# Double-buffering the sum tile of the Hadamard stage, moving the offset scratch into the operand buffer's space, and reordering Pool and TensorE work

A Trainium2 kernel in raw Bass, reviewed for correctness before it was run.

## The reference

~~~python
import numpy as np
import jax
import jax.numpy as jnp
def _softmax(x, axis=-1):
    return jax.nn.softmax(x, axis=axis)
def _gelu(x):
    return jax.nn.gelu(x, approximate=True)
def _silu(x):
    return jax.nn.silu(x)
def _sigmoid(x):
    return jax.nn.sigmoid(x)
def _layernorm(x, axis=-1, eps=1e-05):
    m = jnp.mean(x, axis=axis, keepdims=True)
    v = jnp.var(x, axis=axis, keepdims=True)
    return (x - m) / jnp.sqrt(v + eps)
def _scatter_add(tgt, idx, src, axis=0):
    return tgt.at[idx].add(src)
def _segment_sum(src, seg, n):
    return jax.ops.segment_sum(src, seg, n)
kernel_name = 'mk_conv_preact_d2_conv_nchw768_r2_e7c208'
def setup_inputs(seed: int=0):
    np.random.seed(seed)
    _w = jnp.asarray
    def _rec_inputs():
        import jax
        import jax.numpy as jnp
        _gk = jax.random.key(seed)
        x = -4.65e-05 + 0.9999 * jax.random.normal(jax.random.fold_in(_gk, 1), (16, 384, 32, 32), jnp.float32)
        return x
    x = _rec_inputs()
    def _L0_conv_setup():
        import jax, jax.numpy as jnp
        from jax import lax
        import numpy as np
        H = W = 32
        SCALE = 64.0
        STRIDE = 16
        CHAN_PER_POS = 16
        KSIZE = 3
        SIGMA = 0.5
        BATCH = 16
        def _init_offset_grid():
            offs = []
            n = 3
            for ih in range(-n, n + 1):
                for iw in range(-n, n + 1):
                    if ih == 0 and iw == 0:
                        continue
                    offs.append([iw * STRIDE / SCALE, ih * STRIDE / SCALE])
            return np.array(offs, dtype=np.float32)
        def _displace(x, offset):
            B, C, h, w = x.shape
            F_off = offset.shape[0]
            bind = C // F_off
            off_px = offset * SCALE
            off_int = lax.stop_gradient(jnp.round(off_px))
            sub = off_px - off_int
            dx = jnp.repeat(off_int[:, 0].astype(jnp.int32), bind)
            dy = jnp.repeat(off_int[:, 1].astype(jnp.int32), bind)
            iy = jnp.arange(h)[None, :] - dy[:, None]
            ix = jnp.arange(w)[None, :] - dx[:, None]
            vy = (iy >= 0) & (iy < h)
            vx = (ix >= 0) & (ix < w)
            iyc = jnp.clip(iy, 0, h - 1)
            ixc = jnp.clip(ix, 0, w - 1)
            ch = jnp.arange(C)
            shifted = x[:, ch[:, None, None], iyc[:, :, None], ixc[:, None, :]]
            mask = (vy[:, :, None] & vx[:, None, :]).astype(x.dtype)
            shifted = shifted * mask[None]
            r = jnp.arange(KSIZE, dtype=x.dtype) - KSIZE // 2
            fx = r[None, :]
            fy = r[:, None]
            kx = fx[None] + sub[:, 0][:, None, None]
            ky = fy[None] + sub[:, 1][:, None, None]
            kern = jnp.exp(-(kx * kx + ky * ky) / (2.0 * SIGMA * SIGMA))
            kern = kern / kern.sum(axis=(1, 2), keepdims=True)
            kern_c = jnp.repeat(kern, bind, axis=0)
            out = lax.conv_general_dilated(shifted, kern_c[:, None, :, :], window_strides=(1, 1), padding='SAME', feature_group_count=C, dimension_numbers=('NCHW', 'OIHW', 'NCHW'))
            return out
        key = jax.random.key(seed)
        k1, k2 = jax.random.split(key)
        C = 48 * CHAN_PER_POS
        x = jax.random.normal(k1, (BATCH, C, H, W), dtype=jnp.float32)
        offset = jnp.asarray(_init_offset_grid()) + 0.01 * jax.random.normal(k2, (48, 2), dtype=jnp.float32)
        return {'x': x, 'offset': offset}
    _L0_conv_all = _L0_conv_setup()
    _L0_conv_in = {k: v for k, v in _L0_conv_all.items() if k in ('offset',)}
    del _L0_conv_all
    def _L1_conv_setup():
        import math
        import jax, jax.numpy as jnp
        import numpy as np
        DIM = 384
        TARGET_DIM = 512
        def _hadamard_matrix(n: int) -> np.ndarray:
            H = np.array([[1.0]], dtype=np.float32)
            while H.shape[0] < n:
                H = np.block([[H, H], [H, -H]])
            return H / math.sqrt(n)
        _H = jnp.asarray(_hadamard_matrix(TARGET_DIM))
        key = jax.random.key(seed)
        x = jax.random.normal(key, (16, 384, 56, 56), dtype=jnp.float32)
        return {'x': x}
    _L1_conv_all = _L1_conv_setup()
    _L1_conv_in = {k: v for k, v in _L1_conv_all.items() if k in ()}
    del _L1_conv_all
    return {'x': x, 'L0_conv_offset': _L0_conv_in['offset']}
def reference(x, L0_conv_offset):
    import jax
    import jax.numpy as jnp
    def _L0_conv_ref(x, offset):
        import jax, jax.numpy as jnp
        from jax import lax
        import numpy as np
        H = W = 32
        SCALE = 64.0
        STRIDE = 16
        CHAN_PER_POS = 16
        KSIZE = 3
        SIGMA = 0.5
        BATCH = 16
        def _init_offset_grid():
            offs = []
            n = 3
            for ih in range(-n, n + 1):
                for iw in range(-n, n + 1):
                    if ih == 0 and iw == 0:
                        continue
                    offs.append([iw * STRIDE / SCALE, ih * STRIDE / SCALE])
            return np.array(offs, dtype=np.float32)
        def _displace(x, offset):
            B, C, h, w = x.shape
            F_off = offset.shape[0]
            bind = C // F_off
            off_px = offset * SCALE
            off_int = lax.stop_gradient(jnp.round(off_px))
            sub = off_px - off_int
            dx = jnp.repeat(off_int[:, 0].astype(jnp.int32), bind)
            dy = jnp.repeat(off_int[:, 1].astype(jnp.int32), bind)
            iy = jnp.arange(h)[None, :] - dy[:, None]
            ix = jnp.arange(w)[None, :] - dx[:, None]
            vy = (iy >= 0) & (iy < h)
            vx = (ix >= 0) & (ix < w)
            iyc = jnp.clip(iy, 0, h - 1)
            ixc = jnp.clip(ix, 0, w - 1)
            ch = jnp.arange(C)
            shifted = x[:, ch[:, None, None], iyc[:, :, None], ixc[:, None, :]]
            mask = (vy[:, :, None] & vx[:, None, :]).astype(x.dtype)
            shifted = shifted * mask[None]
            r = jnp.arange(KSIZE, dtype=x.dtype) - KSIZE // 2
            fx = r[None, :]
            fy = r[:, None]
            kx = fx[None] + sub[:, 0][:, None, None]
            ky = fy[None] + sub[:, 1][:, None, None]
            kern = jnp.exp(-(kx * kx + ky * ky) / (2.0 * SIGMA * SIGMA))
            kern = kern / kern.sum(axis=(1, 2), keepdims=True)
            kern_c = jnp.repeat(kern, bind, axis=0)
            out = lax.conv_general_dilated(shifted, kern_c[:, None, :, :], window_strides=(1, 1), padding='SAME', feature_group_count=C, dimension_numbers=('NCHW', 'OIHW', 'NCHW'))
            return out
        return _displace(x, offset)
    def _L1_conv_ref(x):
        import math
        import jax, jax.numpy as jnp
        import numpy as np
        DIM = 384
        TARGET_DIM = 512
        def _hadamard_matrix(n: int) -> np.ndarray:
            H = np.array([[1.0]], dtype=np.float32)
            while H.shape[0] < n:
                H = np.block([[H, H], [H, -H]])
            return H / math.sqrt(n)
        _H = jnp.asarray(_hadamard_matrix(TARGET_DIM))
        B, C, Hs, Ws = x.shape
        xr = jnp.transpose(x, (0, 2, 3, 1)).reshape(-1, DIM)
        xp = jnp.pad(xr, ((0, 0), (0, TARGET_DIM - DIM)))
        y = xp @ _H.astype(x.dtype)
        y = y[:, :DIM]
        y = y.reshape(B, Hs, Ws, C)
        return jnp.transpose(y, (0, 3, 1, 2))
    def _gn(v, G=32, eps=1e-05):
        B_, C_, H_, W_ = v.shape
        g = v.reshape(B_, G, C_ // G, H_, W_)
        m = jnp.mean(g, axis=(2, 3, 4), keepdims=True)
        s = jnp.var(g, axis=(2, 3, 4), keepdims=True)
        return ((g - m) / jnp.sqrt(s + eps)).reshape(v.shape)
    def _ln_c(v, eps=1e-06):
        m = jnp.mean(v, axis=1, keepdims=True)
        s = jnp.var(v, axis=1, keepdims=True)
        return (v - m) / jnp.sqrt(s + eps)
    def _ln_t(v, eps=1e-05):
        m = jnp.mean(v, axis=-1, keepdims=True)
        s = jnp.var(v, axis=-1, keepdims=True)
        return (v - m) / jnp.sqrt(s + eps)
    def _to_tokens(v):
        B_, C_, H_, W_ = v.shape
        return v.reshape(B_, C_, H_ * W_).transpose(0, 2, 1)
    def _from_tokens(t, like):
        B_, C_, H_, W_ = like.shape
        return t.transpose(0, 2, 1).reshape(B_, C_, H_, W_)
    x = x + _L0_conv_ref(_gn(x), L0_conv_offset)
    x = x + _L1_conv_ref(_gn(x))
    return x
_drawn_inputs = setup_inputs
def setup_inputs(seed=0):
    import zlib
    import numpy as np
    out = dict(_drawn_inputs(seed))
    spreads = {}
    factors = {}
    for name, (base, spread) in spreads.items():
        noise = np.random.default_rng([zlib.crc32(name.encode()), seed]).standard_normal(out[name].shape)
        drawn = base * np.exp(spread * noise) if base else spread * noise
        out[name] = jnp.asarray(drawn.astype(out[name].dtype))
    for name, factor in factors.items():
        out[name] = (out[name] * factor).astype(out[name].dtype)
    return out
~~~

## The kernel before

This version passed the check below.

~~~python
import numpy as np
import concourse.bass as bass
from concourse import mybir
from contextlib import ExitStack
FP32 = mybir.dt.float32
FP16 = mybir.dt.float16
INT32 = mybir.dt.int32
ALU = mybir.AluOpType
ACT = mybir.ActivationFunctionType
AX = mybir.AxisListType
BATCH, CHANNELS, HEIGHT, WIDTH = 16, 384, 32, 32
PIXELS = HEIGHT * WIDTH
OFFSETS = 48
BIND = CHANNELS // OFFSETS
PX_SCALE = 64.0
CT = CHANNELS // 128
GROUP = CHANNELS // 32
EPS = 1e-5
TARGET = 512
ROUND = 12582912.0
FAR = 31.5
HALF_SCALE = 256.0
RING = 12
EXTRA = BATCH - RING
DEEP = 3
FAST = 9
TAPS_X, TAPS_Y = WIDTH, 6
MORE_LINKS = 33
CHUNKS = 8
LATE_PATCH = {4: (0, 1), 5: (2,), 6: (3,), 7: (4, 5)}
SUM_PAIRS = [(a, b) for a in range(CT) for b in range(CT) if abs(a - b) <= 1]
CLUSTER = 8
CLUSTERS = OFFSETS // CLUSTER
SP_CLUSTERS, ACT_CLUSTERS = (0, 1, 2), (5, 4, 3)
POOL_LOW = range(3, BATCH, 2)
G_IOTA, G_DX, G_DY, G_NEAR = 0, 48, 83, 92
G_ROW = G_NEAR + 44
G_COL = G_ROW + CHUNKS
G_EYE = G_COL + 1
G_SUM = G_EYE + 128
G_END = G_SUM + 128 * len(SUM_PAIRS)
def geometry_constants():
    g = np.zeros((128, G_END), np.float32)
    p = np.arange(128)
    yi, xi = p // WIDTH, p % WIDTH
    g[:, G_IOTA:G_IOTA + OFFSETS] = np.arange(OFFSETS)
    g[:, G_DX:G_DX + 32] = xi[:, None] - np.arange(32)[None]
    g[:, G_DX + 32:G_DX + 35] = [-1, 0, 1]
    g[:, G_DY:G_DY + 6] = yi[:, None] - np.arange(6)[None] + 1
    g[:, G_DY + 6:G_DY + 9] = [-1, 0, 1]
    g[:, G_NEAR:G_NEAR + 44] = np.abs(g[:, G_DX:G_DX + 44]) <= 1
    g[:, G_ROW:G_ROW + CHUNKS] = 4 * np.arange(CHUNKS)[None] + yi[:, None]
    g[:, G_COL] = xi
    g[:, G_EYE:G_EYE + 128] = np.eye(128)
    for n, (a, b) in enumerate(SUM_PAIRS):
        g[:, G_SUM + 128 * n:G_SUM + 128 * (n + 1)] = (128 * b + p[:, None]) // GROUP == (128 * a + p[None]) // GROUP
    return g
def hadamard_constants():
    h = np.array([[1.0]], np.float32)
    while h.shape[0] < 128:
        h = np.block([[h, h], [h, -h]])
    return np.concatenate([h, -h], axis=1).astype(np.float16)
def place_of(i):
    return (i - EXTRA) % RING
def blocks_in(u):
    return (FAST - u + DEEP - 1) // DEEP
def build(nc, x_pad, offset, geo, had, out):
    ds = bass.ds
    x1_rows = nc.dram_tensor("x1_rows", [CHANNELS, BATCH * PIXELS], FP32).ap()
    stat_rows = nc.dram_tensor("stat_rows", [CHANNELS, BATCH * 2], FP32).ap()
    gn_rows = nc.dram_tensor("gn_rows", [CHANNELS, BATCH * 2], FP32).ap()
    x_bcp = x_pad[:, PIXELS:PIXELS + CHANNELS * PIXELS].rearrange("b (t c n) -> b c t n", t=CT, c=128)
    out_v = out.rearrange("b (t c) h w -> b c t (h w)", t=CT)
    ctx = ExitStack()
    with ctx:
        def sb(name, shape, dt=FP32):
            return ctx.enter_context(nc.sbuf_tensor(name, shape, dt))
        def sem(name):
            return ctx.enter_context(nc.semaphore(name))
        ring = sb("ring", [128, CT, RING, PIXELS])
        blk = sb("blk", [128, 2 * DEEP, PIXELS])
        parts = sb("parts", [128, 2, 2, CT, PIXELS], FP16)
        geo_sb = sb("geo_sb", [128, G_END])
        had_sb = sb("had_sb", [128, 2, 128], FP16)
        off_sb = sb("off_sb", [128, 2 * OFFSETS])
        px = sb("px", [128, 5, OFFSETS])
        wk = sb("wk", [128, 6, OFFSETS])
        rank = sb("rank", [128, OFFSETS])
        scrap = sb("scrap", [128, 4])
        count_f = sb("count_f", [128, 1])
        count_i = sb("count_i", [128, 1], INT32)
        sel = sb("sel", [128, FAST, 5])
        taps = sb("taps", [128, FAST, 44])
        norm = sb("norm", [128, FAST, 2])
        view = sb("view", [128, FAST, CHUNKS + 1])
        place_f = sb("place_f", [128, FAST, 3])
        place = sb("place", [128, FAST, 3], INT32)
        rows = sb("rows", [128, OFFSETS + CLUSTERS], INT32)
        halfstat = sb("halfstat", [128, 4, CT - 1, 2, 6])
        pivot = sb("pivot", [128, BATCH])
        sums = sb("sums", [128, 2, BATCH])
        stat = sb("stat", [128, CT, BATCH, 2])
        gn = sb("gn", [128, CT, BATCH, 2])
        tmp = sb("tmp", [128, 3, CT, BATCH])
        moment = sb("moment", [128, CT, BATCH])
        blk_gn = sb("blk_gn", [128, FAST, 2])
        blk_half = sb("blk_half", [128, DEEP, 2, 6])
        blk_stat = sb("blk_stat", [128, DEEP, 2])
        early = parts[:, :, :, :, :].rearrange("p a b c d -> p (a b c d)").bitcast(FP32)
        wide = early[:, 0:OFFSETS * OFFSETS]
        flip = early[:, 0:2 * PIXELS].rearrange("p (u j c) -> p u j c", u=2, c=128)
        conv_w = early[:, OFFSETS * OFFSETS:OFFSETS * OFFSETS + FAST * TAPS_Y * TAPS_X]\
            .rearrange("p (k y x) -> p k y x", k=FAST, y=TAPS_Y)
        ps = [ctx.enter_context(nc.psum_tensor(f"ps{n}", [128, 2, 512], FP32)) for n in range(4)]
        load_done = [sem(f"load_done{n}") for n in range(4)]
        const_in = sem("const_in")
        dve_link = sem("dve_link")
        stat_done = sem("stat_done")
        sum_stat_done = sem("sum_stat_done")
        rank_done = sem("rank_done")
        place_done = sem("place_done")
        exp_in = sem("exp_in")
        exp_done = sem("exp_done")
        conv_w_done = sem("conv_w_done")
        sum_in = sem("sum_in")
        sum_done = sem("sum_done")
        std_in = sem("std_in")
        std_done = sem("std_done")
        gn_done = sem("gn_done")
        x_in = [sem(f"x_in{u}") for u in range(DEEP)]
        shift_in = [sem(f"shift_in{u}") for u in range(DEEP)]
        gn_in = [sem(f"gn_in{k}") for k in range(FAST)]
        centred = sem("centred")
        flipped = sem("flipped")
        flip_masked = sem("flip_masked")
        convolved = sem("convolved")
        x1_done = sem("x1_done")
        blk_stat_done = sem("blk_stat_done")
        blk_out = [sem(f"blk_out{u}") for u in range(DEEP)]
        xn_done = [sem(f"xn_done{t}") for t in range(CT)]
        mixed = [sem(f"mixed_{name}") for name in ("a", "b")]
        high_done = [sem(f"high_done_{name}") for name in ("a", "b", "w")]
        low_done = [sem(f"low_done_{name}") for name in ("a", "b", "w")]
        product_done = sem("product_done")
        result_done = sem("result_done")
        store_done = [sem(f"store_done{u}") for u in range(2)]
        reload_done = sem("reload_done")
        patch_done = sem("patch_done")
        late_patch_done = sem("late_patch_done")
        stat_patched = sem("stat_patched")
        gn_out = sem("gn_out")
        stat_out = sem("stat_out")
        more_link = sem("more_link")
        more_placed = sem("more_placed")
        more_exp_in = sem("more_exp_in")
        more_exp_done = sem("more_exp_done")
        more_conv_w = sem("more_conv_w")
        more_in = sem("more_in")
        more_centred = sem("more_centred")
        more_flipped = sem("more_flipped")
        more_masked = sem("more_masked")
        more_convolved = sem("more_convolved")
        more_ready = sem("more_ready")
        more_out = sem("more_out")
        more_patched = sem("more_patched")
        block = ctx.enter_context(nc.Block())
        def bc(ap, shape):
            return ap.broadcast_to(shape)
        def first_tile(n):
            return blk[:, n % 2, :]
        def last_tile(n):
            return blk[:, 2 + n % 2, :]
        middle, sum_a = blk[:, 4, :], blk[:, 5, :]
        def mix_a(eng, n):
            eng.wait_ge(xn_done[0], n + 1)
            eng.wait_ge(xn_done[2], n + 1)
            if n >= 1:
                eng.wait_ge(low_done[0], n)
            eng.tensor_tensor(sum_a, first_tile(n), last_tile(n), ALU.add).then_inc(mixed[0], 1)
        def mix_b(eng, n):
            eng.wait_ge(mixed[0], n + 1)
            eng.tensor_tensor(last_tile(n), first_tile(n), last_tile(n), ALU.subtract).then_inc(mixed[1], 1)
        def low(eng, n, s, source):
            eng.wait_ge(high_done[s], n + 1)
            if n >= 2:
                eng.wait_ge(product_done, CT * (n - 1))
            eng.tensor_tensor(parts[:, n % 2, 1, s, :], source, parts[:, n % 2, 0, s, :], ALU.subtract).then_inc(low_done[s], 1)
        def patch(eng, clusters, first, count, signal, ready=None):
            def row_of(n):
                return eng.value_load(rows[0:1, n:n + 1], min_val=0, max_val=CHANNELS - BIND)
            def fetch(f, row):
                tile, part = BIND * f // 128, BIND * f % 128
                eng.dma_start(ring[part:part + BIND, tile, 0:count, :],
                              x1_rows[ds(row, BIND), first * PIXELS:(first + count) * PIXELS]
                              .rearrange("c (b n) -> c b n", n=PIXELS)).then_inc(signal, 16)
            for cluster in clusters:
                members = range(CLUSTER * cluster, CLUSTER * (cluster + 1))
                if ready is None:
                    for f in members:
                        fetch(f, row_of(f))
                else:
                    with eng.If(row_of(OFFSETS + cluster) < FAST * BIND):
                        for f in members:
                            row = row_of(f)
                            with eng.If(row < FAST * BIND):
                                ready()
                                fetch(f, row)
        def fast_blocks_out(eng):
            for u in range(DEEP):
                eng.wait_ge(blk_out[u], 32 * blocks_in(u))
        def patch_kept(eng, clusters, active):
            with eng.If(active > FAST):
                eng.wait_ge(more_out, 32 * (OFFSETS - FAST))
                fast_blocks_out(eng)
                patch(eng, clusters, EXTRA, RING, more_patched)
                eng.wait_ge(more_patched, 16 * OFFSETS)
            patch(eng, clusters, EXTRA, RING, patch_done, lambda: fast_blocks_out(eng))
        @block.sync
        def _(sp):
            sp.dma_start(off_sb[:, :], bc(offset.rearrange("(a f) k -> a (f k)", a=1), [128, 2 * OFFSETS])).then_inc(const_in, 16)
            sp.dma_start(geo_sb[:, :], geo).then_inc(const_in, 16)
            sp.dma_start(had_sb[:, :, :], had.rearrange("p (s n) -> p s n", s=2)).then_inc(const_in, 16)
            for i in range(BATCH):
                if i >= 4:
                    sp.wait_ge(load_done[i % 4], 16 * (i // 4))
                if i >= RING:
                    sp.wait_ge(stat_done, i - RING + 1)
                    sp.wait_ge(sum_stat_done, i - RING + 1)
                sp.dma_start(ring[:, :, place_of(i), :], x_bcp[i]).then_inc(load_done[i % 4], 16)
            def fetch_shifted(k):
                at = sp.value_load(place[0:1, k, 2:3], min_val=1, max_val=PIXELS * (CHANNELS - BIND + 2) - 1)
                if k >= DEEP:
                    sp.wait_ge(flipped, k - DEEP + 1)
                sp.dma_start(blk[:, DEEP + k % DEEP, :],
                             x_pad[:, ds(at, BIND * PIXELS)].rearrange("b (c n) -> b c n", c=BIND)).then_inc(shift_in[k % DEEP], 16)
            def fetch_plain(k):
                at = sp.value_load(place[0:1, k, 1:2], min_val=PIXELS, max_val=PIXELS * (CHANNELS - BIND + 1))
                if k >= DEEP:
                    sp.wait_ge(blk_out[k % DEEP], 32 * (k // DEEP))
                sp.dma_start(blk[:, k % DEEP, :],
                             x_pad[:, ds(at, BIND * PIXELS)].rearrange("b (c n) -> b c n", c=BIND)).then_inc(x_in[k % DEEP], 16)
            def fetch_gn(k):
                at = sp.value_load(place[0:1, k, 0:1], min_val=0, max_val=CHANNELS - BIND)
                sp.dma_start(blk_gn[:, k, :], gn_rows[ds(at, BIND), :].rearrange("c (b k) -> b c k", k=2)).then_inc(gn_in[k], 16)
            sp.wait_ge(place_done, 1)
            for k in range(DEEP):
                fetch_shifted(k)
                fetch_plain(k)
            sp.wait_ge(gn_done, 1)
            sp.dma_start(gn_rows.rearrange("(t c) n -> c t n", t=CT), gn[:, :, :, :].rearrange("c t b k -> c t (b k)")).then_inc(gn_out, 16)
            sp.wait_ge(gn_out, 16)
            for k in range(DEEP):
                fetch_gn(k)
            for k in range(DEEP, FAST + 1):
                if k < FAST:
                    fetch_gn(k)
                    fetch_shifted(k)
                if k > DEEP:
                    fetch_plain(k - 1)
            active = sp.value_load(count_i[0:1, 0:1], min_val=0, max_val=OFFSETS)
            with sp.If(active > FAST):
                for u in range(DEEP):
                    sp.wait_ge(blk_out[u], 32 * blocks_in(u))
                with sp.Fori(FAST, OFFSETS) as k:
                    m = k - FAST
                    sp.wait_ge(more_placed, 1)
                    sp.sem_clear(more_placed)
                    c_at = sp.value_load(place[0:1, 0, 0:1], min_val=0, max_val=CHANNELS - BIND)
                    x_at = sp.value_load(place[0:1, 0, 1:2], min_val=PIXELS, max_val=PIXELS * (CHANNELS - BIND + 1))
                    s_at = sp.value_load(place[0:1, 0, 2:3], min_val=1, max_val=PIXELS * (CHANNELS - BIND + 2) - 1)
                    sp.dma_start(blk[:, 0, :], x_pad[:, ds(x_at, BIND * PIXELS)].rearrange("b (c n) -> b c n", c=BIND)).then_inc(more_in, 16)
                    sp.dma_start(blk[:, DEEP, :], x_pad[:, ds(s_at, BIND * PIXELS)].rearrange("b (c n) -> b c n", c=BIND)).then_inc(more_in, 16)
                    sp.dma_start(blk_gn[:, 0, :], gn_rows[ds(c_at, BIND), :].rearrange("c (b k) -> b c k", k=2)).then_inc(more_in, 16)
                    sp.wait_ge(more_ready, m + 1)
                    sp.dma_start(x1_rows[ds(k * BIND, BIND), :].rearrange("c (b n) -> b c n", b=BATCH), blk[:, 0, :]).then_inc(more_out, 16)
                    sp.dma_start(stat_rows[ds(c_at, BIND), :].rearrange("c (b k) -> b c k", k=2), blk_stat[:, 0, :]).then_inc(more_out, 16)
            def store(i):
                n = i - EXTRA
                sp.wait_ge(result_done, CT * (n + 1))
                if n >= 2:
                    sp.wait_ge(store_done[n % 2], 16 * (n // 2))
                sp.dma_start(out_v[i % BATCH], ring[:, :, place_of(i), :]).then_inc(store_done[n % 2], 16)
            def reload(j):
                sp.wait_ge(store_done[j % 2], 16 * (j // 2 + 1))
                sp.dma_start(ring[:, :, j, :], x_bcp[j]).then_inc(reload_done, 16)
            patch_kept(sp, SP_CLUSTERS, active)
            for n in range(BATCH):
                if n == EXTRA:
                    reload(n - 1)
                store(n + EXTRA)
                if 1 <= n < EXTRA:
                    reload(n - 1)
                if n in LATE_PATCH:
                    if n == min(LATE_PATCH):
                        with sp.If(active > FAST):
                            sp.wait_ge(reload_done, 16 * EXTRA)
                            patch(sp, range(CLUSTERS), 0, EXTRA, more_patched)
                            sp.wait_ge(more_patched, 16 * 2 * OFFSETS)
                    patch(sp, LATE_PATCH[n], 0, EXTRA, late_patch_done, lambda: sp.wait_ge(reload_done, 16 * EXTRA))
            for u in range(2):
                sp.wait_ge(store_done[u], 16 * (BATCH // 2))
        @block.gpsimd
        def _(pool):
            def leave(k, u):
                c_at = pool.value_load(place[0:1, k, 0:1], min_val=0, max_val=CHANNELS - BIND)
                pool.wait_ge(x1_done, k + 1)
                pool.dma_start(x1_rows[BIND * k:BIND * (k + 1), :].rearrange("c (b n) -> b c n", b=BATCH), blk[:, u, :]).then_inc(blk_out[u], 16)
                pool.wait_ge(blk_stat_done, k + 1)
                pool.dma_start(stat_rows[ds(c_at, BIND), :].rearrange("c (b k) -> b c k", k=2), blk_stat[:, u, :]).then_inc(blk_out[u], 16)
            pool.wait_ge(rank_done, 1)
            pool.wait_ge(place_done, 1)
            pool.wait_ge(stat_out, 16)
            for k in range(FAST):
                leave(k, k % DEEP)
            active = pool.value_load(count_i[0:1, 0:1], min_val=0, max_val=OFFSETS)
            fast_blocks_out(pool)
            with pool.If(active > FAST):
                pool.wait_ge(more_out, 32 * (OFFSETS - FAST))
            pool.dma_start(stat[:, :, :, :].rearrange("p t b k -> p t (b k)"),
                          stat_rows.rearrange("(t c) n -> c t n", t=CT)).then_inc(stat_patched, 16)
            for n in range(1, BATCH):
                if n in POOL_LOW:
                    low(pool, n, 2, middle)
                mix_a(pool, n)
                mix_b(pool, n)
        @block.scalar
        def _(act):
            act.wait_ge(exp_in, 1)
            act.activation(taps[:, :, :], taps[:, :, :], ACT.Exp, scale=-2.0).then_inc(exp_done, 1)
            for i in range(BATCH):
                act.wait_ge(load_done[i % 4], 16 * (i // 4 + 1))
                image = ring[:, CT - 1, place_of(i), :]
                if i >= 2:
                    act.wait_ge(sum_stat_done, i - 1)
                unused = [ps[2 * (i % 2) + n][:, :, :].rearrange("p a n -> p (a n)") for n in range(2)]
                act.activation(pivot[:, i:i + 1], image[:, 0:1], ACT.Copy)
                act.activation(unused[0], image, ACT.Identity,
                               bias=image[:, 0:1], scale=-1.0, accum_out=sums[:, 0, i:i + 1])
                act.activation(unused[1], image, ACT.Square,
                               bias=image[:, 0:1], scale=-1.0, accum_out=sums[:, 1, i:i + 1]).then_inc(sum_stat_done, 1)
            act.wait_ge(std_in, 1)
            act.activation(tmp[:, 1, :, :], tmp[:, 1, :, :], ACT.Sqrt).then_inc(std_done, 1)
            def centre(k, u):
                act.wait_ge(shift_in[u], 16 * (k // DEEP + 1))
                act.wait_ge(gn_in[k], 16)
                act.activation(blk[:, DEEP + u, :], blk[:, DEEP + u, :], ACT.Identity,
                               bias=blk_gn[:, k, 0:1], scale=1.0).then_inc(centred, 1)
            act.wait_ge(gn_done, 1)
            act.dma_start(stat_rows.rearrange("(t c) n -> c t n", t=CT), stat[:, :, :, :].rearrange("c t b k -> c t (b k)")).then_inc(stat_out, 16)
            for k in range(FAST):
                centre(k, k % DEEP)
            active = act.value_load(count_i[0:1, 0:1], min_val=0, max_val=OFFSETS)
            with act.If(active > FAST):
                with act.Fori(FAST, OFFSETS) as k:
                    m = k - FAST
                    act.wait_ge(more_exp_in, m + 1)
                    act.activation(taps[:, 0:1, :], taps[:, 0:1, :], ACT.Exp, scale=-2.0).then_inc(more_exp_done, 1)
                    act.wait_ge(more_in, 48 * m + 48)
                    act.activation(blk[:, DEEP, :], blk[:, DEEP, :], ACT.Identity,
                                   bias=blk_gn[:, 0, 0:1], scale=1.0).then_inc(more_centred, 1)
            patch_kept(act, ACT_CLUSTERS, active)
            act.wait_ge(std_in, 2)
            act.activation(tmp[:, 1, :, :], tmp[:, 1, :, :], ACT.Sqrt).then_inc(std_done, 1)
            act.wait_ge(gn_done, 2)
            def normalise(n, t, target):
                i = n + EXTRA
                act.activation(target, ring[:, t, place_of(i), :], ACT.Identity,
                               bias=gn[:, t, i % BATCH, 1:2], scale=gn[:, t, i % BATCH, 0:1]).then_inc(xn_done[t], 1)
            def outer_tiles(n):
                if n == RING:
                    act.wait_ge(late_patch_done, 16 * FAST)
                if n >= 2:
                    act.wait_ge(mixed[1], n - 1)
                normalise(n, 0, first_tile(n))
                if n >= 2:
                    act.wait_ge(low_done[1], n - 1)
                normalise(n, 2, last_tile(n))
            def middle_tile(n):
                if n >= 1:
                    act.wait_ge(low_done[2], n)
                normalise(n, 1, middle)
                if n >= 2:
                    act.wait_ge(product_done, CT * (n - 1))
                act.wait_ge(xn_done[1], n + 1)
                high(n, 2, middle)
            def high_a(n):
                act.wait_ge(mixed[0], n + 1)
                high(n, 0, sum_a)
            def high_b(n):
                act.wait_ge(mixed[1], n + 1)
                high(n, 1, last_tile(n))
            def high(n, s, source):
                act.activation(parts[:, n % 2, 0, s, :], source, ACT.Copy).then_inc(high_done[s], 1)
            act.wait_ge(patch_done, 16 * FAST)
            outer_tiles(0)
            middle_tile(0)
            for n in range(BATCH):
                if n == 0:
                    high_a(n)
                if n + 1 < BATCH:
                    outer_tiles(n + 1)
                if n > 0:
                    high_a(n)
                high_b(n)
                if n + 1 < BATCH:
                    middle_tile(n + 1)
        @block.tensor
        def _(pe):
            pe.wait_ge(const_in, 48)
            def group_sums(turn):
                for step in range(2):
                    pe.wait_ge(sum_in, 2 * turn + step + 1)
                    for n, (a, b) in enumerate(SUM_PAIRS):
                        last = pe.matmul(ps[0][:, step, BATCH * a:BATCH * (a + 1)],
                                         geo_sb[:, G_SUM + 128 * n:G_SUM + 128 * (n + 1)],
                                         stat[:, b, :, 0] if step == 0 else moment[:, b, :],
                                         start=(n == 0), stop=(n == len(SUM_PAIRS) - 1))
                    last.then_inc(sum_done, 1)
            group_sums(0)
            pe.wait_ge(gn_done, 1)
            pe.wait_ge(conv_w_done, 1)
            eye = geo_sb[:, G_EYE:G_EYE + 128]
            def transpose_block(pixels, shifted):
                for j in range(CHUNKS):
                    last = pe.transpose(pixels[:, j // 4, 128 * (j % 4):128 * (j % 4 + 1)],
                                        shifted[:, 128 * j:128 * (j + 1)], eye)
                return last
            def convolve_block(sums, pixels, weights):
                for bank in range(2):
                    seen = 16 * bank
                    for j in range(3 * bank, 3 * bank + 5):
                        lo = max(4 * j - 1, 16 * bank)
                        hi = min(4 * j + 5, 16 * bank + 16)
                        for a, b in ((lo, seen), (seen, hi)):
                            if a < b:
                                last = pe.matmul(sums[:, bank, 32 * (a - 16 * bank):32 * (b - 16 * bank)],
                                                 pixels[:, j, :], weights[:, a - (4 * j - 1):b - (4 * j - 1), :],
                                                 start=(j == 3 * bank), stop=(j == 3 * bank + 4 and b == hi))
                        seen = hi
                return last
            def transposes(k):
                pe.wait_ge(centred, k + 1)
                if k >= 2:
                    pe.wait_ge(flip_masked, k - 1)
                transpose_block(ps[k % 2], blk[:, DEEP + k % DEEP, :]).then_inc(flipped, 1)
            def convolve(k):
                pe.wait_ge(flip_masked, k + 1)
                if k >= 2:
                    pe.wait_ge(x1_done, k - 1)
                convolve_block(ps[2 + k % 2], flip[:, k % 2], conv_w[:, k]).then_inc(convolved, 1)
            transposes(0)
            for k in range(FAST):
                if k + 1 < FAST:
                    transposes(k + 1)
                convolve(k)
            pe.wait_ge(rank_done, 1)
            active = pe.value_load(count_i[0:1, 0:1], min_val=0, max_val=OFFSETS)
            with pe.If(active > FAST):
                pe.wait_ge(x1_done, FAST)
                with pe.Fori(FAST, OFFSETS) as k:
                    m = k - FAST
                    pe.wait_ge(more_centred, m + 1)
                    transpose_block(ps[0], blk[:, DEEP, :]).then_inc(more_flipped, 1)
                    pe.wait_ge(more_masked, m + 1)
                    pe.wait_ge(more_conv_w, m + 1)
                    convolve_block(ps[2], flip[:, 1], conv_w[:, 0]).then_inc(more_convolved, 1)
            group_sums(1)
            operands = (((0, 0), (2, 0)), ((0, 0), (2, 1)), ((2, 0), (1, 0)))
            for n in range(BATCH):
                for m in range(CT):
                    if CT * n + m >= 4:
                        pe.wait_ge(result_done, CT * n + m - 3)
                    sums = ps[(CT * n + m) % 4]
                    for at, (s, sign) in enumerate(operands[m]):
                        pe.wait_ge(low_done[s], n + 1)
                        for h in range(2):
                            for part in range(2):
                                last = pe.matmul(sums[:, h, :], had_sb[:, sign, :],
                                                 parts[:, n % 2, part, s, 512 * h:512 * (h + 1)],
                                                 start=(at == 0 and part == 0), stop=(at == 1 and part == 1))
                    last.then_inc(product_done, 1)
        @block.vector
        def _(dve):
            links = [0]
            def link(ins):
                links[0] += 1
                ins.then_inc(dve_link, 1)
                dve.wait_ge(dve_link, links[0])
            dve.wait_ge(const_in, 48)
            iota = geo_sb[:, G_IOTA:G_IOTA + OFFSETS]
            off_v = off_sb[:, :].rearrange("p (f k) -> p k f", k=2)
            o, rnd = wk[:, 0:2, :], px[:, 1:3, :]
            link(dve.tensor_scalar(o, off_v, PX_SCALE, 64.0, ALU.mult, ALU.min))
            link(dve.tensor_scalar(o, o, -64.0, None, ALU.max))
            link(dve.tensor_scalar(wk[:, 2:4, :], o, ROUND, None, ALU.add))
            link(dve.tensor_scalar(rnd, wk[:, 2:4, :], ROUND, None, ALU.subtract))
            link(dve.tensor_tensor(px[:, 3:5, :], o, rnd, ALU.subtract))
            dve.tensor_copy(px[:, 0, :], iota)
            link(dve.tensor_tensor(wk[:, 4:6, :], rnd, rnd, ALU.mult))
            link(dve.tensor_scalar(wk[:, 4:6, :], wk[:, 4:6, :], FAR * FAR, None, ALU.is_lt))
            link(dve.tensor_tensor(wk[:, 0, :], wk[:, 4, :], wk[:, 5, :], ALU.mult))
            link(dve.tensor_reduce(count_f[:, :], wk[:, 0, :], AX.X, ALU.add))
            dve.tensor_copy(count_i[:, :], count_f[:, :])
            link(dve.scalar_tensor_tensor(wk[:, 1, :], wk[:, 0, :], -float(OFFSETS), iota, ALU.mult, ALU.add))
            wide_v = wide.rearrange("p (f g) -> p f g", f=OFFSETS)
            full = [128, OFFSETS, OFFSETS]
            link(dve.tensor_tensor(wide_v, bc(wk[:, 1:2, :], full),
                                   bc(wk[:, 1, :].rearrange("p (f o) -> p f o", o=1), full), ALU.is_lt))
            link(dve.tensor_reduce(rank[:, :], wide_v, AX.X, ALU.add))
            link(dve.tensor_scalar(wk[:, 0, :], rank[:, :], float(BIND), None, ALU.mult))
            link(dve.tensor_reduce(wk[:, 1, 0:CLUSTERS], wk[:, 0, :].rearrange("p (a b) -> p a b", b=CLUSTER), AX.X, ALU.min))
            dve.tensor_copy(rows[:, 0:OFFSETS], wk[:, 0, :])
            dve.tensor_copy(rows[:, OFFSETS:], wk[:, 1, 0:CLUSTERS]).then_inc(rank_done, 1)
            def slot_parameters(slot_ids, n, link, placed, exp_in, exp_done, exp_count, weighed):
                keep = slice(0, n)
                shape = [128, n, OFFSETS]
                hit = wide[:, 0:n * OFFSETS].rearrange("p (k f) -> p k f", k=n)
                pick = wide[:, n * OFFSETS:2 * n * OFFSETS].rearrange("p (k f) -> p k f", k=n)
                rank_v = rank[:, :].rearrange("p (o f) -> p o f", o=1)
                link(dve.tensor_tensor(hit, bc(rank_v, shape), bc(slot_ids, shape), ALU.is_equal))
                for v in range(5):
                    link(dve.tensor_tensor(pick, hit, bc(px[:, v:v + 1, :], shape), ALU.mult))
                    link(dve.tensor_reduce(sel[:, keep, v], pick, AX.X, ALU.add))
                f, dx, dy = sel[:, keep, 0:1], sel[:, keep, 1:2], sel[:, keep, 2:3]
                link(dve.tensor_scalar(place_f[:, keep, 0:1], f, float(BIND), None, ALU.mult))
                link(dve.tensor_scalar(place_f[:, keep, 1:2], f, float(BIND * PIXELS), float(PIXELS), ALU.mult, ALU.add))
                link(dve.scalar_tensor_tensor(place_f[:, keep, 2:3], dy, -float(WIDTH), dx, ALU.mult, ALU.subtract))
                link(dve.tensor_scalar(place_f[:, keep, 2:3], place_f[:, keep, 2:3], 1.0 - PIXELS, PIXELS - 1.0, ALU.max, ALU.min))
                link(dve.tensor_tensor(place_f[:, keep, 2:3], place_f[:, keep, 2:3], place_f[:, keep, 1:2], ALU.add))
                dve.tensor_copy(place[:, keep, :], place_f[:, keep, :]).then_inc(placed, 1)
                link(dve.tensor_tensor(taps[:, keep, 0:35], bc(geo_sb[:, G_DX:G_DX + 35].rearrange("p (o d) -> p o d", o=1), [128, n, 35]),
                                       bc(sel[:, keep, 3:4], [128, n, 35]), ALU.add))
                link(dve.tensor_tensor(taps[:, keep, 35:44], bc(geo_sb[:, G_DY:G_DY + 9].rearrange("p (o d) -> p o d", o=1), [128, n, 9]),
                                       bc(sel[:, keep, 4:5], [128, n, 9]), ALU.add))
                dve.tensor_tensor(taps[:, keep, :], taps[:, keep, :], taps[:, keep, :], ALU.mult).then_inc(exp_in, 1)
                link(dve.tensor_tensor(view[:, keep, 0:CHUNKS], bc(geo_sb[:, G_ROW:G_ROW + CHUNKS].rearrange("p (o d) -> p o d", o=1), [128, n, CHUNKS]),
                                       bc(dy, [128, n, CHUNKS]), ALU.subtract))
                link(dve.tensor_tensor(view[:, keep, CHUNKS:], bc(geo_sb[:, G_COL:G_COL + 1].rearrange("p (o d) -> p o d", o=1), [128, n, 1]),
                                       dx, ALU.subtract))
                link(dve.tensor_scalar(view[:, keep, :], view[:, keep, :], 15.5, None, ALU.subtract))
                link(dve.tensor_tensor(view[:, keep, :], view[:, keep, :], view[:, keep, :], ALU.mult))
                link(dve.tensor_scalar(view[:, keep, :], view[:, keep, :], 256.0, None, ALU.is_lt))
                link(dve.tensor_tensor(view[:, keep, 0:CHUNKS], view[:, keep, 0:CHUNKS], bc(view[:, keep, CHUNKS:], [128, n, CHUNKS]), ALU.mult))
                dve.wait_ge(exp_done, exp_count)
                link(dve.tensor_tensor(taps[:, keep, :], taps[:, keep, :],
                                       bc(geo_sb[:, G_NEAR:G_NEAR + 44].rearrange("p (o d) -> p o d", o=1), [128, n, 44]), ALU.mult))
                link(dve.tensor_reduce(norm[:, keep, 0:1], taps[:, keep, 32:35], AX.X, ALU.add))
                link(dve.tensor_reduce(norm[:, keep, 1:2], taps[:, keep, 41:44], AX.X, ALU.add))
                link(dve.reciprocal(norm[:, keep, :], norm[:, keep, :]))
                link(dve.tensor_tensor(taps[:, keep, 0:32], taps[:, keep, 0:32], bc(norm[:, keep, 0:1], [128, n, 32]), ALU.mult))
                link(dve.tensor_tensor(taps[:, keep, 35:41], taps[:, keep, 35:41], bc(norm[:, keep, 1:2], [128, n, 6]), ALU.mult))
                link(dve.tensor_tensor(conv_w[:, keep, :, :],
                                       bc(taps[:, keep, 35:41].rearrange("p k (y o) -> p k y o", o=1), [128, n, 6, 32]),
                                       bc(taps[:, keep, 0:32].rearrange("p k (o x) -> p k o x", o=1), [128, n, 6, 32]), ALU.mult))
                dve.tensor_copy(norm[:, keep, :], norm[:, keep, :]).then_inc(weighed, 1)
            def slot_ids(k, n):
                return geo_sb[:, ds(G_IOTA + k, n)].rearrange("p (k o) -> p k o", o=1)
            slot_parameters(slot_ids(0, FAST), FAST, link, place_done, exp_in, exp_done, 1, conv_w_done)
            def combine(i):
                dve.wait_ge(stat_done, i + 1)
                for t in range(CT - 1):
                    last = dve.bn_aggr(stat[:, t, i, :], halfstat[:, i % 4, t, :, :].rearrange("p h s -> p (h s)"))
                return last
            for i in range(BATCH):
                dve.wait_ge(load_done[i % 4], 16 * (i // 4 + 1))
                for t in range(CT - 1):
                    for h in range(2):
                        last = dve.bn_stats(halfstat[:, i % 4, t, h, :], ring[:, t, place_of(i), 512 * h:512 * (h + 1)])
                last.then_inc(stat_done, 1)
                if i >= 1:
                    combine(i - 1)
            link(combine(BATCH - 1))
            dve.wait_ge(sum_stat_done, BATCH)
            deviation, second_moment = tmp[:, 1, 0, :], tmp[:, 2, 0, :]
            link(dve.tensor_scalar(deviation, sums[:, 0, :], 1.0 / PIXELS, None, ALU.mult))
            dve.tensor_tensor(stat[:, CT - 1, :, 0], pivot[:, :], deviation, ALU.subtract)
            link(dve.tensor_tensor(second_moment, deviation, deviation, ALU.mult))
            link(dve.scalar_tensor_tensor(stat[:, CT - 1, :, 1], sums[:, 1, :], 1.0 / PIXELS, second_moment, ALU.mult, ALU.subtract))
            def groupnorm(turn, second):
                mean = stat[:, :, :, 0]
                var = stat[:, :, :, 1]
                dve.memset(scrap[:, 0:1], 0.0).then_inc(sum_in, 1)
                dve.wait_ge(sum_done, 2 * turn + 1)
                group_mean, variance, rstd = (tmp[:, n, :, :] for n in range(3))
                def summed(step):
                    return ps[0][:, step, 0:CT * BATCH].rearrange("p (t b) -> p t b", t=CT)
                link(dve.tensor_scalar(group_mean, summed(0), 1.0 / GROUP, None, ALU.mult))
                link(dve.tensor_tensor(moment[:, :, :], mean, group_mean, ALU.subtract))
                link(dve.tensor_tensor(moment[:, :, :], moment[:, :, :], moment[:, :, :], ALU.mult))
                dve.tensor_tensor(moment[:, :, :], moment[:, :, :], var, ALU.add).then_inc(sum_in, 1)
                dve.wait_ge(sum_done, 2 * turn + 2)
                dve.tensor_scalar(variance, summed(1), 1.0 / GROUP, EPS, ALU.mult, ALU.add).then_inc(std_in, 1)
                dve.wait_ge(std_done, turn + 1)
                link(dve.reciprocal(rstd, variance))
                first, other = gn[:, :, :, 0], gn[:, :, :, 1]
                if not second:
                    dve.tensor_scalar(first, group_mean, -1.0, None, ALU.mult)
                    link(dve.tensor_copy(other, rstd))
                else:
                    link(dve.tensor_scalar(first, rstd, HALF_SCALE, None, ALU.mult))
                    link(dve.scalar_tensor_tensor(other, group_mean, -1.0, first, ALU.mult, ALU.mult))
                dve.memset(scrap[:, 1:2], 0.0).then_inc(gn_done, 1)
            groupnorm(0, False)
            def mask_pixels(pixels, shifted, k):
                return dve.tensor_tensor(pixels, shifted[:, :, :].rearrange("p a (j c) -> p (a j) c", c=128),
                                         bc(view[:, k, 0:CHUNKS].rearrange("p (j o) -> p j o", o=1), [128, CHUNKS, 128]), ALU.mult)
            def add_displaced(x1, sums, rstd):
                return dve.scalar_tensor_tensor(x1, sums[:, :, :].rearrange("p a n -> p (a n)"), rstd, x1, ALU.mult, ALU.add)
            def mask_block(k):
                dve.wait_ge(flipped, k + 1)
                if k >= 2:
                    dve.wait_ge(convolved, k - 1)
                mask_pixels(flip[:, k % 2], ps[k % 2], k).then_inc(flip_masked, 1)
            def add_block(k):
                u = k % DEEP
                dve.wait_ge(convolved, k + 1)
                dve.wait_ge(x_in[u], 16 * (k // DEEP + 1))
                add_displaced(blk[:, u, :], ps[2 + k % 2], blk_gn[:, k, 1:2]).then_inc(x1_done, 1)
                dve.wait_ge(x1_done, k + 1)
                for h in range(2):
                    last = dve.bn_stats(blk_half[:, u, h, :], blk[:, u, 512 * h:512 * (h + 1)])
                link(last)
                dve.bn_aggr(blk_stat[:, u, :], blk_half[:, u, :, :].rearrange("p h s -> p (h s)")).then_inc(blk_stat_done, 1)
            mask_block(0)
            for k in range(FAST):
                if k + 1 < FAST:
                    mask_block(k + 1)
                add_block(k)
            active = dve.value_load(count_i[0:1, 0:1], min_val=0, max_val=OFFSETS)
            with dve.If(active > FAST):
                dve.wait_ge(convolved, FAST)
                for u in range(DEEP):
                    dve.wait_ge(blk_out[u], 32 * blocks_in(u))
                with dve.Fori(FAST, OFFSETS) as k:
                    m = k - FAST
                    step = [0]
                    def more(ins):
                        step[0] += 1
                        ins.then_inc(more_link, 1)
                        dve.wait_ge(more_link, MORE_LINKS * m + step[0])
                    slot_parameters(slot_ids(k, 1), 1, more, more_placed, more_exp_in, more_exp_done, m + 1, more_conv_w)
                    dve.wait_ge(more_flipped, m + 1)
                    mask_pixels(flip[:, 1], ps[0], 0).then_inc(more_masked, 1)
                    dve.wait_ge(more_convolved, m + 1)
                    more(add_displaced(blk[:, 0, :], ps[2], blk_gn[:, 0, 1:2]))
                    for h in range(2):
                        last = dve.bn_stats(blk_half[:, 0, h, :], blk[:, 0, 512 * h:512 * (h + 1)])
                    more(last)
                    dve.memset(scrap[:, 2:3], 0.0)
                    dve.bn_aggr(blk_stat[:, 0, :], blk_half[:, 0, :, :].rearrange("p h s -> p (h s)")).then_inc(more_ready, 1)
                    dve.wait_ge(more_out, 32 * m + 32)
                    dve.memset(scrap[:, 3:4], 0.0)
                    assert step[0] == MORE_LINKS, step[0]
            dve.wait_ge(stat_patched, 16)
            groupnorm(1, True)
            def result(n, m):
                i = n + EXTRA
                dve.wait_ge(product_done, CT * n + m + 1)
                dve.scalar_tensor_tensor(ring[:, m, place_of(i), :], ps[(CT * n + m) % 4][:, :, :].rearrange("p a n -> p (a n)"),
                                         1.0 / (HALF_SCALE * float(np.sqrt(TARGET))), ring[:, m, place_of(i), :],
                                         ALU.mult, ALU.add).then_inc(result_done, 1)
            mix_a(dve, 0)
            mix_b(dve, 0)
            low(dve, 0, 2, middle)
            for n in range(BATCH):
                low(dve, n, 0, sum_a)
                if n >= 1:
                    result(n - 1, 1)
                low(dve, n, 1, last_tile(n))
                if n >= 1:
                    result(n - 1, 2)
                if n + 1 < BATCH and n + 1 not in POOL_LOW:
                    low(dve, n + 1, 2, middle)
                result(n, 0)
            for m in range(1, CT):
                result(BATCH - 1, m)
def kernel(x, L0_conv_offset):
    import concourse.bacc as bacc
    from concourse.bass_utils import run_bass_kernel_spmd
    x = np.ascontiguousarray(x)
    x_pad = np.zeros((BATCH, (CHANNELS + 2) * PIXELS), x.dtype)
    x_pad[:, PIXELS:PIXELS * (CHANNELS + 1)] = x.reshape(BATCH, -1)
    arrays = {"x_pad": x_pad, "offset": np.ascontiguousarray(L0_conv_offset),
              "geo": geometry_constants(), "had": hadamard_constants()}
    nc = bacc.Bacc("TRN2", target_bir_lowering=False, num_devices=1)
    args = [nc.dram_tensor(name, a.shape, mybir.dt.from_np(a.dtype), kind="ExternalInput").ap() for name, a in arrays.items()]
    out = nc.dram_tensor("out", (BATCH, CHANNELS, HEIGHT, WIDTH), FP32, kind="ExternalOutput").ap()
    build(nc, *args, out)
    r = run_bass_kernel_spmd(nc, [arrays], core_ids=[0])
    return r.results[0]["out"]
~~~

## The change

The change lets the Hadamard stage run further ahead. The sum of outer tiles gets a second buffer, so `mix_a` for one image need not wait until the previous image's sum has been split into high and low halves. Room for the new 4 KiB buffer comes from placing `px`, `wk`, `taps` and `place_f` inside the space of `parts`, which is idle until the second stage. Pool forms the sum and difference before its share of the low halves, and TensorE starts each product with the middle tile, which is ready first.

~~~diff
--- before.py
+++ after.py
@@ -78,23 +78,20 @@
         def sem(name):
             return ctx.enter_context(nc.semaphore(name))
         ring = sb("ring", [128, CT, RING, PIXELS])
         blk = sb("blk", [128, 2 * DEEP, PIXELS])
+        other_a = sb("other_a", [128, PIXELS])
         parts = sb("parts", [128, 2, 2, CT, PIXELS], FP16)
         geo_sb = sb("geo_sb", [128, G_END])
         had_sb = sb("had_sb", [128, 2, 128], FP16)
         off_sb = sb("off_sb", [128, 2 * OFFSETS])
-        px = sb("px", [128, 5, OFFSETS])
-        wk = sb("wk", [128, 6, OFFSETS])
         rank = sb("rank", [128, OFFSETS])
         scrap = sb("scrap", [128, 4])
         count_f = sb("count_f", [128, 1])
         count_i = sb("count_i", [128, 1], INT32)
         sel = sb("sel", [128, FAST, 5])
-        taps = sb("taps", [128, FAST, 44])
         norm = sb("norm", [128, FAST, 2])
         view = sb("view", [128, FAST, CHUNKS + 1])
-        place_f = sb("place_f", [128, FAST, 3])
         place = sb("place", [128, FAST, 3], INT32)
         rows = sb("rows", [128, OFFSETS + CLUSTERS], INT32)
         halfstat = sb("halfstat", [128, 4, CT - 1, 2, 6])
         pivot = sb("pivot", [128, BATCH])
@@ -110,8 +107,16 @@
         wide = early[:, 0:OFFSETS * OFFSETS]
         flip = early[:, 0:2 * PIXELS].rearrange("p (u j c) -> p u j c", u=2, c=128)
         conv_w = early[:, OFFSETS * OFFSETS:OFFSETS * OFFSETS + FAST * TAPS_Y * TAPS_X]\
             .rearrange("p (k y x) -> p k y x", k=FAST, y=TAPS_Y)
+        spare = OFFSETS * OFFSETS + FAST * TAPS_Y * TAPS_X
+        px = early[:, spare:spare + 5 * OFFSETS].rearrange("p (v f) -> p v f", v=5)
+        spare += 5 * OFFSETS
+        wk = early[:, spare:spare + 6 * OFFSETS].rearrange("p (v f) -> p v f", v=6)
+        spare += 6 * OFFSETS
+        taps = early[:, spare:spare + FAST * 44].rearrange("p (k d) -> p k d", k=FAST)
+        spare += FAST * 44
+        place_f = early[:, spare:spare + FAST * 3].rearrange("p (k d) -> p k d", k=FAST)
         ps = [ctx.enter_context(nc.psum_tensor(f"ps{n}", [128, 2, 512], FP32)) for n in range(4)]
         load_done = [sem(f"load_done{n}") for n in range(4)]
         const_in = sem("const_in")
         dve_link = sem("dve_link")
@@ -169,15 +174,17 @@
         def first_tile(n):
             return blk[:, n % 2, :]
         def last_tile(n):
             return blk[:, 2 + n % 2, :]
-        middle, sum_a = blk[:, 4, :], blk[:, 5, :]
+        middle = blk[:, 4, :]
+        def sum_a(n):
+            return blk[:, 5, :] if n % 2 == 0 else other_a[:, :]
         def mix_a(eng, n):
             eng.wait_ge(xn_done[0], n + 1)
             eng.wait_ge(xn_done[2], n + 1)
-            if n >= 1:
-                eng.wait_ge(low_done[0], n)
-            eng.tensor_tensor(sum_a, first_tile(n), last_tile(n), ALU.add).then_inc(mixed[0], 1)
+            if n >= 2:
+                eng.wait_ge(low_done[0], n - 1)
+            eng.tensor_tensor(sum_a(n), first_tile(n), last_tile(n), ALU.add).then_inc(mixed[0], 1)
         def mix_b(eng, n):
             eng.wait_ge(mixed[0], n + 1)
             eng.tensor_tensor(last_tile(n), first_tile(n), last_tile(n), ALU.subtract).then_inc(mixed[1], 1)
         def low(eng, n, s, source):
@@ -318,12 +325,12 @@
                 pool.wait_ge(more_out, 32 * (OFFSETS - FAST))
             pool.dma_start(stat[:, :, :, :].rearrange("p t b k -> p t (b k)"),
                           stat_rows.rearrange("(t c) n -> c t n", t=CT)).then_inc(stat_patched, 16)
             for n in range(1, BATCH):
+                mix_a(pool, n)
+                mix_b(pool, n)
                 if n in POOL_LOW:
                     low(pool, n, 2, middle)
-                mix_a(pool, n)
-                mix_b(pool, n)
         @block.scalar
         def _(act):
             act.wait_ge(exp_in, 1)
             act.activation(taps[:, :, :], taps[:, :, :], ACT.Exp, scale=-2.0).then_inc(exp_done, 1)
@@ -384,9 +391,9 @@
                 act.wait_ge(xn_done[1], n + 1)
                 high(n, 2, middle)
             def high_a(n):
                 act.wait_ge(mixed[0], n + 1)
-                high(n, 0, sum_a)
+                high(n, 0, sum_a(n))
             def high_b(n):
                 act.wait_ge(mixed[1], n + 1)
                 high(n, 1, last_tile(n))
             def high(n, s, source):
@@ -464,9 +471,9 @@
                     pe.wait_ge(more_masked, m + 1)
                     pe.wait_ge(more_conv_w, m + 1)
                     convolve_block(ps[2], flip[:, 1], conv_w[:, 0]).then_inc(more_convolved, 1)
             group_sums(1)
-            operands = (((0, 0), (2, 0)), ((0, 0), (2, 1)), ((2, 0), (1, 0)))
+            operands = (((2, 0), (0, 0)), ((2, 1), (0, 0)), ((2, 0), (1, 0)))
             for n in range(BATCH):
                 for m in range(CT):
                     if CT * n + m >= 4:
                         pe.wait_ge(result_done, CT * n + m - 3)
@@ -662,9 +669,9 @@
             mix_a(dve, 0)
             mix_b(dve, 0)
             low(dve, 0, 2, middle)
             for n in range(BATCH):
-                low(dve, n, 0, sum_a)
+                low(dve, n, 0, sum_a(n))
                 if n >= 1:
                     result(n - 1, 1)
                 low(dve, n, 1, last_tile(n))
                 if n >= 1:
~~~

## The check

The check is the build for the chip, then a run in the instruction-level simulator with its race detector on. The run must end, and the outputs must be finite and agree with the reference within bounds. The ways it can end:

A. it passes
B. a data race: two accesses to the same memory (SBUF, PSUM or DRAM) that nothing orders, a PSUM bank conflict among them
C. a semaphore race: a wait that different increments can meet, or an increment or clear that is not ordered with a wait and can change what the wait sees
D. deadlock or hang: instructions wait on each other for ever, whether the build finds the cycle, the simulator stops, or the run times out
E. NaN or inf turns up in an output or on the way
F. wrong values: finite, but they differ from the reference by more than the check allows
G. a read of memory that was never written or still holds another tile's data, or an access out of bounds
H. the build refuses the kernel: no space, an operand or instruction that the hardware rules do not allow, or a check of the builder such as low-precision accumulation
I. the chip stops the program with an error

## The review, before the run

**Space.** `other_a` adds 4096 bytes per partition, and the four moved tensors free 3804. My total is about 209.7 kB against the roughly 208 KiB (212,992 bytes) the Trainium skill's SBUF page gives as usable, so it fits.

**Aliases in `early`.** `parts` holds 6144 fp32 words.
- `wide` takes 0–2304 and `conv_w` 2304–4032.
- `px` takes 4032–4272, `wk` to 4560, `taps` to 4956 and `place_f` to 4983. Nothing overlaps.
- `flip` covers 0–2048, so `px` survives for the extra-block loop.
- The first write to `parts` is ScalarE's `high(0, 2, middle)`, after `act.wait_ge(gn_done, 2)`. VectorE signals that after all its uses of the scratch, and after its waits for ScalarE's own `Exp` on `taps`.
- Views, dtypes and indexing follow the existing `conv_w` pattern.

**Reuse of the sum tile.** `mix_a(n)` rewrites the buffer of n-2 after `low_done[0] >= n-1`. That is `low(n-2, 0)`, which itself waited for `high_done[0]`. Both readers are finished, and `other_a` has no earlier use.

**TensorE.** Each product keeps the same pairs and signs. `start` is still on the first matmul of each bank, and the two halves sit in separate banks. `result_done` still guards the four PSUM tensors.

**Deadlock.** Pool's `low(n, 2, middle)` now follows `mix_b(n)`. It needs `high_done[2] >= n+1`, produced by ScalarE at the end of trip n-1. `mix_a(n)` needs `outer_tiles(n)` from trip n-1 and `low(n-2, 0)`. ScalarE's `middle_tile(n+1)` needs `low(n, 2)`, which follows `mix_b(n)`. No cycle appears.

**Semaphores with two producers.** `low_done[2]` is raised by VectorE and Pool. `middle_tile(n)` waits for `low_done[2] >= n` before `high(n, 2, …)`, so those increments form a chain.

`mixed[0]` and `mixed[1]` are raised by VectorE for image 0 and by Pool from image 1. The old `mix_a(1)` waited for `low_done[0] >= 1`. VectorE raises that in `low(dve, 0, 0, …)`, after both `mix_a(dve, 0)` and `mix_b(dve, 0)`, so that wait ordered the handover. The new guard `if n >= 2` removes it at n = 1.

What remains for image 1:
- ScalarE runs `high_a(0)`, which waits for `mixed[0] >= 1`, then `outer_tiles(1)`, then `high_b(0)`. With n = 1, `outer_tiles` has no wait on `mixed[1]` or `low_done[1]`.
- Pool's `mix_a(1)` waits for both `xn_done` counts to reach 2. Through `high_a(0)` this follows VectorE's `mix_a(0)`, so `mixed[0]` stays ordered.
- Pool's `mix_b(1)` waits for `mixed[0] >= 2` and increments `mixed[1]`. Nothing on this path depends on VectorE's `mix_b(0)`.

The two increments of `mixed[1]`, VectorE's `mix_b(0)` and Pool's `mix_b(1)`, are therefore unordered. ScalarE's `high_b(0)` waits for `mixed[1] >= 1`, and either increment can meet it. If Pool's came first, `high_b(0)` would read `last_tile(0)` before the difference is written there.

In practice VectorE is far ahead: Pool must wait for two normalisations and its own addition. Values would probably be right, but a race detector that follows ordering rather than timing should object. Elsewhere the code splits or chains its semaphores carefully, which suggests the detector is strict about this.

The least trusted place is `if n >= 2: eng.wait_ge(low_done[0], n - 1)` in `mix_a`, for what it no longer orders at n = 1.

Chances: A 13%, B 6%, C 75%, D 2%, E 0.5%, F 1%, G 1%, H 1%, I 0.5%.

Forecast: C

## The result

The version failed with a semaphore race.

~~~text
SemaphoreRace: Pool (I-3411) increments semaphore 146:mixed_b from 1 to 2 and is not ordered after Activation (I-4660)'s wait for it >= 1, which can be met by DVE (I-6281) (incremented it to 1) and also by this update: on hardware the wait may pass after either.
~~~

## The repair

A later version passed the same check. Against the failing version:

~~~diff
--- before.py
+++ after.py
@@ -325,6 +325,8 @@
                 pool.wait_ge(more_out, 32 * (OFFSETS - FAST))
             pool.dma_start(stat[:, :, :, :].rearrange("p t b k -> p t (b k)"),
                           stat_rows.rearrange("(t c) n -> c t n", t=CT)).then_inc(stat_patched, 16)
+            for s in range(2):
+                pool.wait_ge(high_done[s], 1)
             for n in range(1, BATCH):
                 mix_a(pool, n)
                 mix_b(pool, n)
~~~

## Why

**The two producers.** `mixed[1]` (the tool's `mixed_b`) is raised by `mix_b`. VectorE runs it for image 0 through `mix_b(dve, 0)`, and Pool runs it from image 1 on. ScalarE's `high_b(0)` waits for `mixed[1] >= 1` and then reads `last_tile(0)`, which VectorE's subtraction rewrites in place.

The count alone does not say which engine supplied the 1. The wait is sound only if Pool's first increment cannot come before VectorE's.

**What ordered them before.** The old `mix_a(1)` contained
`if n >= 1:` / `eng.wait_ge(low_done[0], n)`.
For n = 1 Pool thus waited for `low_done[0] >= 1`. Only VectorE raises that semaphore, first in `low(dve, 0, 0, sum_a)`, which stands after `mix_b(dve, 0)` in its program. The line guarded the single sum buffer and, as a side effect, put Pool's `mix_b(1)` after VectorE's `mix_b(0)`.

**What the change removed.** With two sum buffers the guard became
`if n >= 2:` / `eng.wait_ge(low_done[0], n - 1)`.
That is right for buffer reuse, but it leaves no such wait at n = 1. The remaining path is:
- VectorE's `mix_a(0)` raises `mixed[0]` to 1.
- ScalarE passes `high_a(0)` and runs `outer_tiles(1)`, which has no wait on `mixed[1]`, raising both `xn_done` counts to 2.
- Pool passes the two `xn_done` waits, runs `mix_a(1)`, then `mix_b(1)`.

VectorE's `mix_b(0)` is not on this path, and ScalarE's `high_b(0)` comes after `outer_tiles(1)`. So Pool's increment is ordered neither after VectorE's increment nor after ScalarE's wait. In the simulated run VectorE did come first: the tool has DVE taking the semaphore to 1 and Pool "from 1 to 2".

**Which wait.** ScalarE waits for `mixed[1] >= 1` twice: in `high_b(0)` and in `outer_tiles(2)`. Before the second, `middle_tile(1)` has waited for `low_done[2] >= 1`, which VectorE raises after its `mix_b(0)`. By reading, `high_b(0)` is the exposed one; the message does not name it.

**The repair.** Before its loop Pool now runs `pool.wait_ge(high_done[s], 1)` for s = 0 and 1. `high_done[1]` is raised only by ScalarE, first in `high_b(0)`, after that wait has passed. At that moment only VectorE can have raised `mixed[1]`, since Pool's first increment lies beyond the new wait. This is a cure: it adds the missing order. It makes no cycle, because `high_b(0)` needs nothing that Pool does after the new wait; what ScalarE needs from Pool, such as the DMA that raises `stat_patched`, is issued before it.

By reading, s = 1 does the work for `mixed_b`. The s = 0 wait adds nothing there, since `high_a(0)` precedes `high_b(0)` on ScalarE; dropping it was not run. The later version has no other edits, so the scratch aliasing, second sum buffer, TensorE operand order and Pool's new order within a trip stand unchanged and passed.

**Not settled.** The version before the change passed although Pool's increment was not ordered after ScalarE's wait, only after VectorE's increment. That suggests ordering the two producers is enough. A wait by Pool for `low_done[0] >= 1` before its loop should then also do (not run).

## On a chip

It could do harm in principle: the Trainium skill's architecture page says engines run in parallel and synchronise only through semaphores, so a VectorE subtraction later than Pool's first increment of `mixed[1]` could let ScalarE take the high half from the old contents of `last_tile(0)`. By the code the damage would be limited, because `low(dve, 0, 1, ...)` later subtracts the stored high half from the finished difference, so the two halves would still sum to it up to fp16 rounding. No chip run is shown, and in the simulated run VectorE's increment came first.

## The review in hindsight

The review forecast C and named the pair the tool reported: VectorE's `mix_b(0)` and Pool's `mix_b(1)`, both able to meet `high_b(0)`'s wait. The deciding step was to ask what else the deleted wait had ordered: "The old `mix_a(1)` waited for `low_done[0] >= 1`", raised after `mix_b(dve, 0)`. It then followed the waits left in Pool's `mix_a(1)` and `mix_b(1)` and separated `mixed[0]`, which stays ordered through `high_a(0)`, from `mixed[1]`, which does not.

One small gap: it did not mention that ScalarE waits for `mixed[1] >= 1` a second time, in `outer_tiles(2)`, and that `low_done[2]` in `middle_tile(1)` covers that wait. This does not affect the forecast.

## What to carry to other kernels

When a buffer is doubled and its reuse wait is relaxed by one trip, list everything the old wait ordered, not only the buffer it names. Look hardest at the first trips, where the relaxed guard disappears and where work may pass from one engine to another. If two engines take turns raising one semaphore, find at each handover the chain of waits that puts the next engine's increment after the previous engine's; a simulated run in the intended order does not replace that chain.
